# A change to a kernel

A Trainium2 kernel in raw Bass. Each change is traced through the code before it is run; then its result is given, and at the end why.

## The inputs

From the reference program:

~~~python
kernel_name = 'mk_gnn_preln_d1_gnn_r8_b86b4c'
_drawn_inputs = setup_inputs
def setup_inputs(seed: int=0):
    np.random.seed(seed)
    _w = jnp.asarray
    def _rec_inputs():
        import jax
        import jax.numpy as jnp
        _gk = jax.random.key(seed)
        x = -0.000202 + 1 * jax.random.normal(jax.random.fold_in(_gk, 1), (12500, 64), jnp.float32)
        src = jax.random.randint(jax.random.fold_in(_gk, 2), (400000,), 0, 12500, jnp.int32)
        dst = jax.random.randint(jax.random.fold_in(_gk, 3), (400000,), 0, 12500, jnp.int32)
        _o = jnp.argsort(dst, stable=True)
        src = src[_o]
        dst = dst[_o]
        return (x, src, dst)
    x, src, dst = _rec_inputs()
    def _L0_gnn_setup():
        import jax, jax.numpy as jnp
        import numpy as np
        N = 12500
        E = 150000
        D = 64
        L = 3
        key = jax.random.key(seed)
        ks = jax.random.split(key, 8)
        s = 1.0 / np.float32(np.sqrt(D))
        x = jax.random.normal(ks[0], (N, D), jnp.float32)
        edge_index = jax.random.randint(ks[1], (2, E), 0, N, dtype=jnp.int32)
        W1 = jax.random.normal(ks[2], (L, D, D), jnp.float32) * s
        b1 = jnp.zeros((L, D), jnp.float32)
        W2 = jax.random.normal(ks[3], (L, D, D), jnp.float32) * s
        b2 = jnp.zeros((L, D), jnp.float32)
        Wf = jax.random.normal(ks[4], (D, D), jnp.float32) * s
        bf = jnp.zeros((D,), jnp.float32)
        return {'x': x, 'edge_index': edge_index, 'W1': W1, 'b1': b1, 'W2': W2, 'b2': b2, 'Wf': Wf, 'bf': bf}
    _L0_gnn_all = _L0_gnn_setup()
    _L0_gnn_in = {k: v for k, v in _L0_gnn_all.items() if k in ('W1', 'b1', 'W2', 'b2', 'Wf', 'bf')}
    del _L0_gnn_all
    return {'x': x, 'src': src, 'dst': dst, 'L0_gnn_W1': _L0_gnn_in['W1'], 'L0_gnn_b1': _L0_gnn_in['b1'], 'L0_gnn_W2': _L0_gnn_in['W2'], 'L0_gnn_b2': _L0_gnn_in['b2'], 'L0_gnn_Wf': _L0_gnn_in['Wf'], 'L0_gnn_bf': _L0_gnn_in['bf']}
def setup_inputs(seed=0):
    import zlib
    import numpy as np
    out = dict(_drawn_inputs(seed))
    spreads = {'L0_gnn_b1': (0.0, 0.1), 'L0_gnn_b2': (0.0, 0.1), 'L0_gnn_bf': (0.0, 2.0)}
    factors = {'x': 119.276}
    for name, (base, spread) in spreads.items():
        noise = np.random.default_rng([zlib.crc32(name.encode()), seed]).standard_normal(out[name].shape)
        drawn = base * np.exp(spread * noise) if base else spread * noise
        out[name] = jnp.asarray(drawn.astype(out[name].dtype))
    for name, factor in factors.items():
        out[name] = (out[name] * factor).astype(out[name].dtype)
    return out
~~~

## The kernel

This version passes the check below. Parts that the changes do not touch are left out, as marked.

~~~python
from contextlib import ExitStack
import numpy as np
import concourse.bass as bass
from concourse import mybir
from concourse.alu_op_type import AluOpType as ALU
F32, F16, F8 = mybir.dt.float32, mybir.dt.float16, mybir.dt.float8e4
I32, U16, U8 = mybir.dt.int32, mybir.dt.uint16, mybir.dt.uint8
ACT = mybir.ActivationFunctionType
AX = mybir.AxisListType
ds = bass.ds
P = 128
N, D, L, E = 12500, 64, 3, 400000
# ... lines 13 to 15 left out
HALF = NP // 2
# ... lines 17 to 19 left out
HI = 32
# ... lines 21 to 29 left out
EP = 125
EC = E // EP
FAN = EC // GRAN
LAST_START = (E - WIN) // GRAN
KG = 7
# ... lines 35 to 38 left out
WEIGHT_UNIT = 2.0 ** -6
NIBBLE = 16
BUILD = WT
# ... lines 42 to 45 left out
QW = P // QN
# ... lines 47 to 49 left out
COLS = 2 * WORDS + 1
# ... lines 51 to 53 left out
NB = 448
SBB = 4
SBC = NB * SBB
SBH = SBC // 2
SBT = SBC // P
SB = NP // SBC
CK = 7
CH = KT // CK
RING = 4
ROUND = 2
ROUNDS = CH // ROUND
UNITS = ROUNDS * SB
AHEAD = KG + 1
FUSED = BUILD - AHEAD
RING0 = 3
# ... lines 69 to 74 stand in the diff
EARLY_PEAKS = {1: 2 * (SB - 2), 2: 2 * (SB - 1)}
SCALED = 2.0 ** 10
SCALED_LIMIT = 2.0 ** 15
# ... lines 78 to 81 left out
def gnn_kernel(nc, x, src, dst, W1, b1, W2, b2, Wf, bf, out):
    ctx = ExitStack()
    with ctx:
        def sb(name, shape, dt):
            return ctx.enter_context(nc.sbuf_tensor(name, shape, dt))
# ... lines 87 to 97 left out
        hT = sb("hT", [P, HALF], F32)
# ... lines 99 to 102 left out
        Wfs = sb("Wfs", [D, D], F32)
        W1b = sb("W1b", [P, L, P], F32)
        W2b = sb("W2b", [P, L, P], F32)
        Wfb = sb("Wfb", [P, P], F32)
        b1s = sb("b1s", [P, L], F32)
        b2s = sb("b2s", [P, L], F32)
        b2row = sb("b2row", [P, L, D], F32)
        bfrow = sb("bfrow", [P, D], F32)
        ident = sb("ident", [P, P], F32)
        ident16 = sb("ident16", [P, P], F16)
        ones = sb("ones", [P, P], F32)
# ... lines 114 to 121 left out
        stat = sb("stat", [P, 4, KT], F32)
        peak = sb("peak", [P, BUILD], F32)
        scal = sb("scal", [P, L, 8], F32)
        good = sb("good", [P, 4], F32)
        fits = sb("fits", [P, L, 2], F32)
        good_i = sb("good_i", [1, 1], I32)
        row_edges = sb("row_edges", [P, BUILD * QN, QW], F16)
        key_now = sb("key_now", [P, 2, 2, P // 2, 2], F16)
        keys_row = sb("keys_row", [P, 2, WIN], F16)
# ... lines 131 to 136 stand in the diff
            size = {F32: 4, I32: 4, F16: 2, U16: 2, U8: 1}[dt]
            n = size * int(np.prod(shape))
            assert at % 4 == 0 and at + n <= ARENA
            v = arena[0:rows, at:at + n].bitcast(dt)
            if len(shape) == 2:
                v = v.rearrange("p (a b) -> p a b", a=shape[0])
            if len(shape) == 3:
                v = v.rearrange("p (a b c) -> p a b c", a=shape[0], b=shape[1])
            return v, at + n
        dst_t, at = view(0, [EC], I32, EP)
        src_t, at = view(at, [EC], I32, EP)
        pk, at = view(at, [FAN, 2 * GRAN], I32, EP)
        e1, at = view(at, [EC], I32, EP)
        e2, at = view(at, [EC], I32, EP)
        shift, at = view(at, [EP], F32, EP)
        firsts, at = view(at, [FAN], F32, EP)
        e4, at = view(at, [EC], I32, EP)
        halves_seen, at = view(at, [KT, 6], F32)
# ... lines 155 to 161 left out
        step = parts[:].rearrange("p k c -> p (k c)").bitcast(F32)
# ... lines 163 to 167 left out
        hot_r, at = view(0, [SLOTS, HW, P], F16)
        hot_c, at = view(at, [SLOTS, HW, CPITCH], F16)
        stage, at = view(at, [2, HBYTES // 2], U16)
        ctile, build_end = view(at, [2, HBYTES], U8)
        acc_high, at = view(build_end, [SB, 2, NB], F32)
        ring0, at = view(at, [RING0, CK * SBH], U8)
        spread, at = view(at, [WIDE, 2, CK * SBH], U8)
        win, at = view(at, [WR, 2 * WIN], I32)
# ... lines 176 to 179 left out
        win_keys = win_half[:, :, :, 2 * GRAN:4 * GRAN].rearrange("p t c (j g) -> p t j c g", j=2)
        hot_c8 = hot_c.rearrange("p h c w -> p (h c w)").bitcast(F8).rearrange(
# ... lines 182 to 188 stand in the diff
        ring_last, at = view(at, [CK * SBH], U8)
        assert at <= build_end
# ... lines 191 to 193 left out
        def kept_sums(st, b):
            return acc_low[:, st, b, :] if b < 2 else acc_high[:, st, b - 2, :]
        tile_h, at = view(0, [D], F32)
        tile_agg, at = view(at, [D], F32)
        tile_x, at = view(at, [D], F32)
        tile_z, at = view(at, [D], F32)
        tile_hn, at = view(at, [D], F32)
        tile_m, at = view(at, [D], F32)
        zT_g, at = view(at, [P], F32, D)
        uT_g, at = view(at, [P], F32, D)
        hT_g, at = view(at, [P], F32, D)
        vT_g, at = view(at, [P], F32, D)
        e_dst, at = view(at, [1], I32)
        e_src, at = view(at, [1], I32)
        e_to, at = view(at, [1], I32)
        e_srcf, at = view(at, [1], F32)
        e_seen, at = view(at, [1], F32)
        e_msg, at = view(at, [D], F32)
        e_agg, at = view(at, [D], F32)
        e_diag, at = view(at, [P], F32)
        e_same, at = view(at, [P], F32)
        e_before, at = view(at, [P], F32)
        below, at = view(at, [P], F32)
        ps = ctx.enter_context(nc.psum_tensor("ps", [P, 8, 512], F32))
        s = {n: sem(n) for n in (
# ... lines 219 to 222 left out
            "norm_made", "rows_relative", "keys_turned", "keys_kept", "cols_made", "rows_made", "hots_made",
            "batch_multiplied", "batch_kept", "counts_turned",
# ... lines 225 to 232 stand in the diff
            "tensor", "scalar", "vector", "loaded", "stored", "zeros_made", "agg_cleared", "below_made")}
        es = [{n: sem(f"edges_{n}_{l}") for n in (
            "dst_loaded", "src_loaded", "messages", "sums", "vector", "tensor", "added")} for l in range(L)]
# ... lines 236 to 245 left out
        def wait_alone(eng, semaphore, value):
            eng.wait_ge(semaphore, value)
            if not isinstance(value, int):
                eng.sem_inc(passed[{"SP": "sync", "Activation": "scalar", "PE": "tensor", "Pool": "gpsimd"}[eng.engine.name]], 1)
# ... lines 250 to 258 left out
        def general(eng, tile, edges):
            eng.wait_ge(s["verdict"], 1)
            fine = eng.value_load(good_i[0:1, 0:1], min_val=0, max_val=1)
            with eng.If(fine < 1):
                for l in range(-1, L):
# ... lines 264 to 267 left out
                    if edges is not None and l < L - 1:
# ... lines 269 to 271 left out
        key_bank = ps[:, 3, :].bitcast(F16)[:, 0:KINDS * P].rearrange("p (j c) -> p j c", j=KINDS)
        def product(quarter):
# ... lines 274 to 279 stand in the diff
                return (0, 1)
            return (n // 2,) if n % 2 == 0 and 2 <= n // 2 < CH else ()
        def unit_of(j):
            return j - AHEAD if j >= AHEAD else -1
        def chunks_before(g):
            return UNITS * ROUND + g * CH
        TAIL_UNITS = UNITS - FUSED
# ... lines 287 to 293 left out
        def _(sp):
# ... lines 295 to 361 left out
            def load_stretch(sbase, l):
                g = sbase + (l - 1) * SB
                for c in range(CH):
                    if c >= RING:
                        wait_alone(sp, s["counts_unpacked"], chunks_before(g) + c - RING + 1)
                    elif not isinstance(g, int):
                        before = max(k for k in range(CH) if k % RING == c % RING)
# ... lines 369 to 391 left out
            def store_out(st):
                sp.wait_ge(s["out_made"], 2 * (st + 1))
                for piece in range(len(X_PIECES)):
                    to, frm = stretch_rows(out, st, piece, out_t)
# ... lines 396 to 408 left out
            def tile(l, i):
# ... lines 410 to 416 left out
                before = tiles_before("vector", l, i)
# ... lines 418 to 437 left out
        def _(pool):
# ... lines 439 to 456 left out
            nc.gpsimd.tensor_scalar(node_less[:], node_less[:], 1.0, -0.5, ALU.mult, ALU.add).then_inc(s["constants_made"], 1)
            nc.gpsimd.tensor_scalar(row_base[:], row_base[:], -HI * HROWS / RK_UNIT, 0.0, ALU.mult, ALU.add).then_inc(
                s["constants_made"], 1)
            nc.gpsimd.tensor_scalar(row_iota[:], row_iota[:], 1.0 / RK_UNIT, 0.0, ALU.mult, ALU.add).then_inc(
# ... lines 461 to 464 left out
            nc.gpsimd.tensor_copy(ident16[:], ident[:]).then_inc(s["constants_made"], 1)
# ... lines 466 to 478 left out
                    windows_gathered[t % WR], 16)
            def share_peak(l):
# ... lines 481 to 489 stand in the diff
                pool.wait_ge(s["keys_kept"], k // 2 + 1)
                pool.wait_ge(s["cols_made"], k + 1)
                nc.gpsimd.tensor_tensor(pairs, pairs,
                                        weight_now[:, h * HW:(h + 1) * HW].unsqueeze(2).to_broadcast([P, HW, WORDS // 2]),
                                        ALU.mult).then_inc(s["hots_made"], 1)
            for t in range(WR):
                gather(t)
            for k in range(BUILD * HG):
# ... lines 498 to 512 stand in the diff
            def edges(l):
                if l == 0:
                    nc.gpsimd.affine_select(out=below, in_=ones[:], compare_op=ALU.is_gt, fill=0.0, base=0,
                                            pattern=[[-1, P]], channel_multiplier=1).then_inc(gs["below_made"], 1)
                with pool.Fori(0, EDGE_CHUNKS) as c:
# ... lines 518 to 528 left out
        def _(dve):
# ... lines 530 to 535 left out
            def node_steps(n):
                places = range(n * KG, (n + 1) * KG)
                for run in ([p for p in places if p < EVENS], [p for p in places if p >= EVENS]):
                    if run:
                        a, b = run[0], run[-1] + 1
                        last = v.tensor_scalar(step[0:EP, a * P:b * P], nodes[:, 0:(b - a) * P], float(2 * P * pair_at(a)), tops,
# ... lines 542 to 570 left out
            for t, loaded, count in zip(BOTH, ("x_even_loaded", "x_odd_loaded"), (32, 16)):
                dve.wait_ge(s[loaded], count)
                for k in range(t.start, t.stop):
                    last = v.bn_stats(halves_seen[:, k, :], msg[:, k, :])
# ... lines 575 to 614 left out
            def keep_message(m):
                n = min(MB, HALF_T - m * MB)
                dve.wait_ge(s["message0_done"], m + 1)
                to = halves[:, m * MB:m * MB + n, :, :]
# ... lines 619 to 656 left out
                v.tensor_scalar(c[5], c[4], SCALED, None, ALU.mult).then_inc(s["scale_made"], 1)
# ... lines 658 to 663 left out
            def check_scale(l):
                dve.wait_ge(s["peak_found"], BLOCKS + l * 2 * SB)
                link(v.tensor_reduce(fits[:, l, 0:1], peak[:, EARLY_PEAKS[l]:2 * SB], AX.X, ALU.max), dve)
                link(v.tensor_scalar(fits[:, l, 1:2], fits[:, l, 0:1], scal[:, l, 5:6], SCALED_LIMIT, ALU.mult, ALU.is_le), dve)
            def unpack_tail(n):
                u, c = n // ROUND, n % ROUND
                dve.wait_ge(round_loaded[n % RING0], 16 * (n // RING0 + 1))
                if c == 0 and u > FUSED:
                    dve.wait_ge(s["counts_used"], u - FUSED)
                else:
                    dve.wait_ge(s["sums_done"], SBB * u)
                packed = ring0[:, n % RING0, :].bitcast(U16)
                v.tensor_scalar(spread[:, n % WIDE, 0, :].bitcast(U16), packed, 0x0F0F, None, ALU.bitwise_and)
                v.tensor_scalar(spread[:, n % WIDE, 1, :].bitcast(U16), packed, 4, 0x0F0F, ALU.logical_shift_right,
                                ALU.bitwise_and).then_inc(s["counts_unpacked"], 1)
            def unpack(sbase, l, c, after):
                g = sbase + (l - 1) * SB + after
                dve.wait_ge(counts_loaded[c % RING], (g * SLOT_LOADS[c % RING] + c // RING + 1) * 16)
                if c >= WIDE:
                    dve.wait_ge(s["counts_used"], used_before(g) + c - WIDE + 1)
                elif c == WIDE - 1:
                    dve.wait_ge(s["sums_done"], (UNITS + g) * SBB)
                else:
                    dve.wait_ge(s["counts_used"], used_before(g))
                packed = ring(c % RING).bitcast(U16)
                v.tensor_scalar(spread[:, c % WIDE, 0, :].bitcast(U16), packed, 0x0F0F, None, ALU.bitwise_and)
                v.tensor_scalar(spread[:, c % WIDE, 1, :].bitcast(U16), packed, 4, 0x0F0F, ALU.logical_shift_right,
# ... lines 691 to 707 stand in the diff
                bank = ps[:, 6 + w, 0:n * P].rearrange("p (k w d) -> p k w d", w=2, d=D)
                dve.wait_ge(s["m_done"], g * 2 + w + 1)
                if l < L - 1:
                    to = halves[:, ds(i * 7 + first, n), :, :]
                    v.tensor_tensor(to, bank, b2row[:, l + 1:l + 2, :].unsqueeze(1).to_broadcast([P, n, 2, D]),
                                    ALU.add).then_inc(s["m_kept"], 1)
                    dve.wait_ge(s["m_kept"], g * 2 + w + 1)
                    v.tensor_reduce(peak[:, ds(i * 2 + w, 1)], to, AX.XYZ, ALU.max,
                                    apply_absolute_value=True).then_inc(s["peak_found"], 1)
                else:
# ... lines 718 to 724 stand in the diff
                    v.tensor_tensor(to, to, old, ALU.add).then_inc(s["out_made"], 1)
            def stretch(l, i, before, last=False):
                read_sums(*before)
                first = before[0] < l
# ... lines 729 to 731 left out
                    finish(0, SB - 2, 1)
                    lower_parts(1, 4)
# ... lines 734 to 739 stand in the diff
                        finish(*before, c - 8)
                        if last and c == 9 and l < L - 1:
                            find_peak(l + 1, BLOCKS + l * 2 * SB + EARLY_PEAKS[l + 1], EARLY_PEAKS[l + 1])
# ... lines 743 to 746 left out
                    if last and l < L - 1 and c >= 11:
# ... lines 748 to 755 left out
            for k in range(BUILD * HG):
# ... lines 757 to 769 left out
                if k >= 3 and k % 2 == 1 and k // 2 - 1 < BLOCKS:
                    keep_message(k // 2 - 1)
                if k == SCALE_AT - 1:
                    find_peak(0, BLOCKS, BLOCKS)
                if k == SCALE_AT:
                    dve.wait_ge(s["peak_turned"], 1)
                    v.tensor_reduce(scal[0:1, 0, 7:8], ps[0:1, 2, 0:P], AX.X, ALU.max).then_inc(s["peak_row"], 1)
                if k == SCALE_AT + 1:
# ... lines 778 to 783 stand in the diff
            unpack_tail(ROUND * FUSED + 1)
            unpack_tail(ROUND * FUSED + 2)
            for i in range(SB):
# ... lines 787 to 792 stand in the diff
                    finish(0, i - 2, 1)
                if i < SB - 1:
                    unpack_tail(n + 2)
            find_peak(1, BLOCKS + EARLY_PEAKS[1], EARLY_PEAKS[1])
# ... lines 797 to 800 left out
            for l in range(1, L):
# ... lines 802 to 804 left out
                with dve.Fori(1, SB - 1) as i:
                    stretch(l, i, (l, i - 1))
                stretch(l, SB - 1, (l, SB - 2), True)
# ... lines 808 to 813 stand in the diff
            link(v.tensor_scalar(good[:, 2:3], good[:, 2:3], float(E), None, ALU.is_equal), dve)
            link(v.tensor_scalar(good[:, 3:4], good[:, 3:4], float(P), None, ALU.is_equal), dve)
            v.tensor_tensor(good_i[:], good[0:1, 2:3], good[0:1, 3:4], ALU.mult).then_inc(s["verdict"], 1)
            def tile(l, i):
                if l == -1 and isinstance(i, int):
# ... lines 819 to 823 left out
                else:
                    v.tensor_tensor(tile_z, tile_h, tile_agg, ALU.add).then_inc(gs["vector"], 1)
                if 0 <= l < L - 1:
                    dve.wait_ge(gs["tensor"], pe_before + 4)
                    v.tensor_tensor(tile_hn, ps[:, 3, 0:D], b2row[:, l, :], ALU.add).then_inc(gs["vector"], 1)
                dve.wait_ge(gs["tensor"], pe_before + TILE_SIGNALS["tensor"][l + 1])
                if l < L - 1:
                    v.tensor_tensor(tile_m, ps[:, 5, 0:D], b2row[:, l + 1, :], ALU.add).then_inc(gs["vector"], 1)
                else:
                    n = TAIL if isinstance(i, int) else P
                    v.tensor_tensor(tile_m[0:n], ps[0:n, 5, 0:D], bfrow[0:n], ALU.add).then_inc(gs["vector"], 1)
                    dve.wait_ge(gs["vector"], tiles_before("vector", l, i) + 2)
                    v.tensor_tensor(tile_m[0:n], tile_m[0:n], tile_x[0:n], ALU.add).then_inc(gs["vector"], 1)
# ... lines 837 to 857 left out
        def _(act):
            a = nc.scalar
            weights = [(W1s[0:D], W1.rearrange("l k m -> k l m")), (W1s[D:P], W1.rearrange("l k m -> k l m")),
# ... lines 861 to 867 left out
            for to, frm in weights:
                if to.ndim == 3 and to.shape[0] == P and frm.ndim == 2:
                    to = to.rearrange("p l d -> p (l d)")
# ... lines 871 to 873 left out
            def count_fans(n):
# ... lines 875 to 878 left out
                for k in range(KG):
                    a.activation(sign_out[:, n % 2, k, :], fan(n)[:, k, 0:FAN], ACT.Sign, scale=-1.0,
                                 bias=node_less[:, n * KG + k:n * KG + k + 1], accum_out=signs[:, n * KG + k:n * KG + k + 1])
# ... lines 882 to 886 left out
            def make_h0(m):
                for k in range(2 * MB * m, min(2 * MB * (m + 1), KT)):
                    last = a.activation(stacked_h0[:, k // 2, k % 2, :], msg[:, k, :], ACT.Relu, scale=stat[:, 2, k:k + 1],
                                        bias=stat[:, 0, k:k + 1])
                last.then_inc(s["h0_made"], 1)
            def relate_rows(t):
# ... lines 893 to 896 left out
                a.activation(by_units(rk_now[:]), win_row[:, t % WR, :, :], ACT.Identity, scale=1.0 / RK_UNIT,
                             bias=row_base[:, t:t + 1]).then_inc(s["rows_relative"], 1)
            def keep_keys(t, u):
# ... lines 900 to 905 left out
                a.copy(weight_now[:, u * P // 2:(u + 1) * P // 2], key_bank[:, 2, u * P // 2:(u + 1) * P // 2]).then_inc(
# ... lines 907 to 912 left out
            def keep_h0(m):
                n = min(MB, HALF_T - m * MB) * P
                act.wait_ge(s["h0_turned"], m + 1)
                a.copy(hT[:, m * MB * P:m * MB * P + n], ps[:, 1, 0:n]).then_inc(s["h0_kept"], 1)
            make_h0(1)
            def keep_batch(q):
# ... lines 919 to 922 left out
                to = stage[:, h % 2, :].rearrange("p (m g two) -> p g m two", g=HI, two=2)[:, q % 2 * QW:(q % 2 + 1) * QW, :, :]
                a.activation(to, product(q)[:, :, 0:2 * LP].rearrange("p c (m two) -> p c m two", two=2), ACT.Copy,
                             scale=1.0 / WEIGHT_UNIT)
                a.activation(row_edges[:, q, :], product(q)[:, :, COLS - 1], ACT.Copy).then_inc(s["batch_kept"], 1)
            def keep_sums(u, b, bank):
# ... lines 928 to 934 stand in the diff
                    if n < CH - ROUND:
                        act.wait_ge(s["sums_done"], SBB * (FUSED + 1))
                    else:
                        act.wait_ge(s["sums_done"], SBB * UNITS)
                    act.wait_ge(s["m_kept"], 2 * (n // ROUND + 1))
                if l == 2:
                    last = SB - 1
                    if n < CH - 1:
                        act.wait_ge(s["counts_used"], used_before(last) + n + 1)
                    else:
                        act.wait_ge(s["sums_done"], (UNITS + SB) * SBB)
                    if n >= EARLY[l]:
                        act.wait_ge(s["m_kept"], 2 * l * SB)
                a.activation(parts[:, t, 0:D], msg[:, t, :], ACT.Copy, scale=scal[:, l, 5:6]).then_inc(s["upper_made"], 1)
            for k in range(BUILD * HG):
# ... lines 950 to 957 left out
                if k % 2 == 0 and k // 2 < BLOCKS:
                    if k // 2 + 2 < BLOCKS:
# ... lines 960 to 963 left out
                if k % 2 == 1 and k // 2 < BLOCKS:
                    m, n = k // 2, min(MB, HALF_T - k // 2 * MB) * P
# ... lines 966 to 971 stand in the diff
                for n in parts_at(k):
                    if n == 0:
                        act.wait_ge(s["message_kept"], BLOCKS)
# ... lines 975 to 1001 stand in the diff
            for n in range(EARLY[1]):
                upper_parts(1, n)
# ... lines 1004 to 1007 left out
            with act.Fori(1, SB - 1) as i:
                epilogue(1, i)
            act.wait_ge(s["scale_made"], 3)
# ... lines 1011 to 1019 left out
            def tile(l, i):
# ... lines 1021 to 1023 left out
                a.copy(zT_g, ps[0:D, 0, 0:P]).then_inc(gs["scalar"], 1)
                if l >= 0:
                    act.wait_ge(gs["tensor"], pe_before + 2)
                    a.activation(uT_g, ps[0:D, 1, 0:P], relu, bias=b1s[0:D, l:l + 1]).then_inc(gs["scalar"], 1)
# ... lines 1028 to 1034 left out
        def _(pe):
# ... lines 1036 to 1040 left out
            for n in range(GROUPS):
# ... lines 1042 to 1044 left out
                for k in range(KG):
                    c = (n * KG + k) * P
                    last = t.matmul(fan(n)[:, k, 0:FAN + 1], step[0:EP, c:c + P], rises, start=True, stop=True)
# ... lines 1048 to 1050 left out
            def turn_keys(n):
# ... lines 1052 to 1056 left out
                for j in range(2):
                    last = t.transpose(key_bank[:, 1 + j, :], keys_row[:, j, :], ident16[:])
# ... lines 1059 to 1061 left out
            def turn_h0(m):
# ... lines 1063 to 1065 left out
                for c in range(min(MB, HALF_T - m * MB)):
                    last = t.transpose(ps[:, 1, c * P:(c + 1) * P],
                                       stacked_h0[:, MB * m + c, :, :].rearrange("p w d -> p (w d)"), ident[:])
                last.then_inc(s["h0_turned"], 1)
            def multiply_group(k):
# ... lines 1071 to 1073 left out
                for q in (2 * k, 2 * k + 1):
                    if q >= PSLOTS:
                        pe.wait_ge(s["batch_kept"], q - PSLOTS + 1)
                    for c in range(QW):
                        w = q % 2 * QW + c
                        last = t.matmul(product(q)[:, c, 0:COLS], hot_r[:, slot, w, :], hot_c8[:, slot, w, 0:COLS], start=True,
                                        stop=True)
                    last.then_inc(s["batch_multiplied"], 1)
            def make_hidden(m):
# ... lines 1083 to 1085 left out
                else:
                    pe.wait_ge(s["hidden0_kept"], m)
                pe.wait_ge(s["h0_kept"], m + 1)
                t.matmul(ps[:, 0, 0:n], W1b[:, 0, :], hT[:, m * MB * P:m * MB * P + n], start=True, stop=True).then_inc(
                    s["hidden0_done"], 1)
            def make_message(m):
                pe.wait_ge(s["hidden0_kept"], m + 1)
                if m:
                    pe.wait_ge(s["message_kept"], m)
                for c in range(min(MB, HALF_T - m * MB)):
                    last = t.matmul(ps[:, 2, c * P:(c + 1) * P], uS[:, c * P:(c + 1) * P], W2b[:, 0, :], start=True, stop=True)
                last.then_inc(s["message0_done"], 1)
            def add_kept(u, b, bank):
                t.matmul(ps[:, bank, 0:NB], ident[:], kept_sums(u % SB, b), start=True, stop=False)
            def multiply_chunk(u, c, b, bank, stop):
# ... lines 1101 to 1107 stand in the diff
                if b == 0:
                    pe.wait_ge(s["parts_made"], ROUND * (u // SB + 1))
                if SBB * u + b >= 2:
                    pe.wait_ge(s["sums_kept"], SBB * u + b - 1)
                else:
                    pe.wait_ge(s["hidden0_kept"], BLOCKS)
                if u >= SB:
                    add_kept(u, b, b % 2)
                for c in range(ROUND):
# ... lines 1117 to 1124 stand in the diff
                multiply_group(k)
                if k == SCALE_AT:
                    pe.wait_ge(s["peak_row"], 1)
                    t.matmul(ps[:, 2, P:P + 1], ones[0:1, :], scal[0:1, 0, 7:8], start=True, stop=True).then_inc(
                        s["peak_spread"], 1)
                if k % 2 == 0 and k // 2 < BLOCKS:
                    turn_h0(k // 2)
                if k % 2 == 1 and k // 2 < BLOCKS:
                    make_hidden(k // 2)
                if k % 2 == 0 and 1 <= k // 2 <= BLOCKS:
                    make_message(k // 2 - 1)
                if h == 1 and j < BUILD - 1:
                    turn_keys(j + 1)
                if unit_of(j) >= 0:
                    add_bank(unit_of(j), h)
# ... lines 1140 to 1168 stand in the diff
                    if l == 0 and g:
                        pe.wait_ge(s["m_kept"], 2 * (g - 1) + w + 1)
                    first, tiles = FINISH[w]
                    for k in range(tiles):
                        c = (first + k) * P
                        last = t.matmul(ps[:, 6 + w, k * P:(k + 1) * P], frm[:, c:c + P], weights, start=True, stop=True)
                    last.then_inc(s["m_done"], 1)
            def multiply_stretch(l, i, before):
                g = i + l * SB
                for c in range(CH):
                    wait_alone(pe, s["counts_unpacked"], chunks_before(g - SB) + c + 1)
                    if isinstance(i, int):
# ... lines 1181 to 1191 stand in the diff
                        if stop:
                            last.then_inc(s["sums_done"], 1)
# ... lines 1194 to 1223 stand in the diff
                    multiply_stretch(l, i, (l, i - 1))
            for n in range(8):
                mlp_stage(L - 1, SB - 1, n)
            def tile(l, i):
                act_before = tiles_before("scalar", l, i)
                wait_alone(pe, gs["vector"], tiles_before("vector", l, i) + 1)
                t.transpose(ps[0:D, 0, 0:P], tile_z, ident[:]).then_inc(gs["tensor"], 1)
# ... lines 1231 to 1244 left out
                else:
                    t.matmul(ps[:, 5, 0:D], h, Wfs[:], start=True, stop=True).then_inc(gs["tensor"], 1)
            def edges(l):
                with pe.Fori(0, EDGE_CHUNKS) as c:
                    wait_alone(pe, es[l]["vector"], c * 7 + 2)
                    t.matmul(ps[:, 6, 0:P], ones[:], e_diag, start=True, stop=True).then_inc(es[l]["tensor"], 1)
# ... lines 1251 to 1270 left out
~~~

## The check

Each version is built for the chip and then run in the instruction-level simulator with its race detector on. The run must end, and the outputs must be finite and agree with the reference within bounds. A version can fail by a data race, a semaphore race, a deadlock, NaN or inf, wrong values, a read of memory that it has not written, or a refusal by the build. The simulator fills memory that was never written with NaN and refuses most reads of bytes that still belong to an earlier tile. The race detector takes semaphore waits and drains, with what follows from them, as order. Queue order serves between TensorE's matmuls and transposes, except in the row-tile case below; on another engine it does not order a compute instruction's write after an earlier compute instruction's read, whatever the distance. It also counts as data races, when nothing orders them, two engines on one PSUM bank and 32-partition quadrant, reads included; two matmuls from different row tiles of one tiling mode into one bank and quadrant; and two Pool instructions in which different Q7 cores both read or both write the same 16 partitions, the cores being counted from each operand's start partition. A wait on an engine's compute instruction covers its earlier compute instructions. Most reads of SBUF or PSUM bytes last written under another tensor's name are refused, padding included.

## Change 1, to the kernel above

~~~diff
--- before.py
+++ after.py
@@ -69,6 +69,7 @@
 MB = 4
 BLOCKS = -(-HALF_T // MB)
 FINISH = [(0, 4), (4, 3)]
+BANKS = (0, 2, 1, 3)
 WIDE = 2
 SLOT_LOADS = [len(range(s, CH, RING)) for s in range(RING)]
 EARLY = {1: CH - 4, 2: CH - 2}
@@ -131,6 +132,8 @@
         weight_now = sb("weight_now", [P, P], I32)
         rk_now = sb("rk_now", [P, WIN], F16)
         uS = sb("uS", [P, MB * P], F32)
+        b1_next = sb("b1_next", [P, L], F32)
+        bf_last = sb("bf_last", [P, D], F32)
         ARENA = 108032
         arena = sb("arena", [P, ARENA], U8)
         def view(at, shape, dt, rows=P):
@@ -182,7 +185,6 @@
             "p (h c b) -> p h c b", h=SLOTS, c=HW)
         zP, at = view(0, [SBC], F32)
         U, at = view(at, [SBH], F32)
-        hN, at = view(at, [SBH], F32)
         V, at = view(at, [SBH], F32)
         x_t, at = view(at, [SBT, D], F32)
         out_t, at = view(at, [SBT, D], F32)
@@ -225,8 +227,8 @@
                         "counts_stored_0", "counts_stored_1",
             "hidden0_done", "hidden0_kept", "message0_done", "message_kept",
             "peak_found", "peak_made", "peak_shared", "peak_turned", "peak_row", "peak_spread", "scale_made", "upper_made", "parts_made",
-            "low_unpacked", "counts_unpacked", "counts_used", "sums_kept", "sums_done", "sums_read", "u_done", "u_kept", "h_done", "h_kept", "h_saved",
-            "v_done", "v_kept", "m_done", "m_kept", "x_again", "out_done", "out_made", "out_read", "out_stored",
+            "low_unpacked", "counts_unpacked", "counts_used", "sums_kept", "sums_done", "sums_read", "u_done", "u_added", "u_kept", "own_done", "own_kept", "v_kept",
+            "weights_turned", "weights_copied", "weights_multiplied", "weights_fused", "m_done", "m_kept", "x_again", "out_done", "out_made", "out_read", "out_stored",
             "good_made", "good_shared", "verdict",
         )}
         gs = {n: sem("general_" + n) for n in (
@@ -274,6 +276,7 @@
             bank = 4 + 2 * (quarter % PSLOTS)
             return ps[:, bank:bank + 2, :].rearrange("p two n -> p (two n)").rearrange("p (c n) -> p c n", n=PITCH)
         SCALE_AT = 2 * BLOCKS + 2
+        FUSE_AT = SCALE_AT + 10
         def parts_at(k):
             n = k - SCALE_AT
             if n == 2:
@@ -481,9 +484,6 @@
                 pool.wait_ge(s["peak_made"], l + 1)
                 nc.gpsimd.partition_all_reduce(scal[:, l, 1:2], scal[:, l, 0:1], P, bass.bass_isa.ReduceOp.max).then_inc(
                     s["peak_shared"], 1)
-            def save_h(l, i):
-                pool.wait_ge(s["h_kept"], (i + l * SB) * 2 + 2)
-                nc.gpsimd.tensor_copy(hT[:, ds(i * SBH, SBH)], hN).then_inc(s["h_saved"], 1)
             def weigh(k):
                 h = k % HG
                 pairs = hot_c[:, k % SLOTS, :, 0:WORDS].bitcast(I32)
@@ -498,15 +498,8 @@
                 weigh(k)
                 if k % HG == 2 and k // HG + WR < WT:
                     gather(k // HG + WR)
-            with pool.Fori(0, SB - 2) as i:
-                save_h(0, i)
             share_peak(1)
-            save_h(0, SB - 2)
-            save_h(0, SB - 1)
-            with pool.Fori(0, SB - 1) as i:
-                save_h(1, i)
             share_peak(2)
-            save_h(1, SB - 1)
             pool.wait_ge(s["good_made"], 1)
             nc.gpsimd.partition_all_reduce(good[:, 2:4], good[:, 0:2], P, bass.bass_isa.ReduceOp.add).then_inc(
                 s["good_shared"], 1)
@@ -691,17 +684,26 @@
                                 ALU.bitwise_and).then_inc(s["counts_unpacked"], 1)
             def read_sums(l, i):
                 g = i + l * SB
-                for b in range(SBB):
-                    dve.wait_ge(s["sums_done"], (UNITS - SB + g) * SBB + b + 1)
-                    if l and b == 0:
-                        dve.wait_ge(s["h_saved"], l * SB)
+                for n, b in enumerate(BANKS):
+                    dve.wait_ge(s["sums_done"], (UNITS - SB + g) * SBB + n + 1)
                     cols = slice(b * NB, (b + 1) * NB)
-                    own = slice(b // 2 * D, b // 2 * D + D)
-                    other = slice(D - b // 2 * D, P - b // 2 * D)
-                    v.tensor_scalar(zP[other, cols], ps[other, b, 0:NB], scal[other, l, 6:7], None, ALU.mult)
-                    v.scalar_tensor_tensor(zP[own, cols], ps[own, b, 0:NB], scal[own, l, 6:7],
-                                           hT[own, ds(i * SBH + b % 2 * NB, NB)], ALU.mult,
-                                           ALU.add).then_inc(s["sums_read"], 1)
+                    if l == 0:
+                        if i == 0:
+                            dve.wait_ge(s["sums_kept"], SBB * (UNITS - SB))
+                        v.scalar_tensor_tensor(zP[:, cols], ps[:, b, 0:NB], scal[:, 0, 6:7], kept_sums(i, b), ALU.mult,
+                                               ALU.add).then_inc(s["sums_read"], 1)
+                    else:
+                        v.tensor_scalar(zP[:, cols], ps[:, b, 0:NB], scal[:, l, 6:7], None, ALU.mult).then_inc(
+                            s["sums_read"], 1)
+            def add_own(l, i, b):
+                g = i + l * SB
+                if l:
+                    dve.wait_ge(s["own_kept"], 2 * l * SB)
+                else:
+                    dve.wait_ge(s["hidden0_kept"], BLOCKS)
+                dve.wait_ge(s["u_done"], g * 2 + b + 1)
+                v.tensor_tensor(U[:, b * NB:(b + 1) * NB], ps[:, 4 + b, 0:NB], hT[:, ds(i * SBH + b * NB, NB)],
+                                ALU.add).then_inc(s["u_added"], 1)
             def finish(l, i, w):
                 g = i + l * SB
                 first, n = FINISH[w]
@@ -718,7 +720,7 @@
                     to, old = (a.rearrange("p (k w) d -> p k w d", w=2)[:, first:first + n, :, :] for a in (out_t, x_t))
                     if w == 0 and not (isinstance(i, int) and i == 0):
                         dve.wait_ge(s["out_stored"], 48 * i)
-                    v.tensor_tensor(to, bank, bfrow[:].unsqueeze(1).unsqueeze(1).to_broadcast([P, n, 2, D]),
+                    v.tensor_tensor(to, bank, bf_last[:].unsqueeze(1).unsqueeze(1).to_broadcast([P, n, 2, D]),
                                     ALU.add).then_inc(s["m_kept"], 1)
                     dve.wait_ge(s["m_kept"], g * 2 + w + 1)
                     dve.wait_ge(s["x_again"], 48 * i + 48)
@@ -734,6 +736,8 @@
                 for c in range(1, CH):
                     if not (l == 1 and first and c == 1):
                         unpack(i, l, c, 0)
+                    if c in (2, 3):
+                        add_own(*before, c - 2)
                     if l == 1 and first and c + 4 < EARLY[1] + 2:
                         lower_parts(1, c + 4)
                     if c in (8, 9):
@@ -778,6 +782,10 @@
                     make_scale(0)
                 for n in parts_at(k - 2):
                     lower_parts(0, n)
+                if k == FUSE_AT + 2:
+                    dve.wait_ge(s["weights_fused"], 1)
+                    v.tensor_tensor(bf_last[:], bfrow[:], ps[:, 2, 3 * P + L:3 * P + L + D], ALU.add).then_inc(
+                        s["weights_fused"], 1)
             for k in range(BUILD * HG - LAG, BUILD * HG):
                 turn_counts(k)
             unpack_tail(ROUND * FUSED)
@@ -787,6 +795,8 @@
                 n = ROUND * (UNITS - SB + i)
                 if i:
                     read_sums(0, i - 1)
+                    add_own(0, i - 1, 0)
+                    add_own(0, i - 1, 1)
                 unpack_tail(n + 1)
                 if i >= 2:
                     finish(0, i - 2, 0)
@@ -808,6 +818,8 @@
             link(v.tensor_tensor(good[:, 1:2], good[:, 1:2], fits[:, 1, 1:2], ALU.mult), dve)
             v.tensor_tensor(good[:, 1:2], good[:, 1:2], fits[:, 2, 1:2], ALU.mult).then_inc(s["good_made"], 1)
             read_sums(L - 1, SB - 1)
+            add_own(L - 1, SB - 1, 0)
+            add_own(L - 1, SB - 1, 1)
             finish(L - 1, SB - 1, 0)
             finish(L - 1, SB - 1, 1)
             dve.wait_ge(s["good_shared"], 1)
@@ -928,7 +940,19 @@
                 act.wait_ge(s["sums_done"], SBB * u + b + 1)
                 if u < SB and b < 2:
                     act.wait_ge(s["parts_made"], ROUND * (u + 1))
-                a.activation(kept_sums(u % SB, b), ps[:, bank, 0:NB], ACT.Copy).then_inc(s["sums_kept"], 1)
+                a.activation(kept_sums(u % SB, b), ps[:, bank, 0:NB], ACT.Copy,
+                             scale=scal[:, 0, 6:7] if u >= UNITS - 2 * SB else 1.0).then_inc(s["sums_kept"], 1)
+            def copy_weights():
+                act.wait_ge(s["weights_turned"], 1)
+                a.copy(uS[:, 0:3 * P], ps[:, 2, 0:3 * P])
+                a.activation(uS[0:D, 3 * P:4 * P], ones[0:D, :], ACT.Copy, scale=b2s[0:D, L - 1:L]).then_inc(
+                    s["weights_copied"], 1)
+            def keep_weights():
+                act.wait_ge(s["weights_multiplied"], 1)
+                for l in range(L - 1):
+                    a.copy(W1b[:, l + 1, :], ps[:, 2, l * P:(l + 1) * P])
+                    a.activation(b1_next[:, l:l + 1], ps[:, 2, 3 * P + l:3 * P + l + 1], ACT.Identity, bias=b1s[:, l + 1:l + 2])
+                a.copy(Wfb[:], ps[:, 2, (L - 1) * P:L * P]).then_inc(s["weights_fused"], 1)
             def upper_parts(l, n):
                 t = slice(n * CK, (n + 1) * CK)
                 if l == 1:
@@ -966,6 +990,7 @@
                     act.wait_ge(s["hidden0_done"], m + 1)
                     if m:
                         act.wait_ge(s["message0_done"], m)
+                    a.activation(hT[:, m * MB * P:m * MB * P + n], ps[:, 0, 0:n], ACT.Identity, bias=b1s[:, 0:1])
                     a.activation(uS[:, 0:n], ps[:, 0, 0:n], ACT.Relu, bias=b1s[:, 0:1]).then_inc(s["hidden0_kept"], 1)
                 if h in (1, 3) and j < BUILD - 1:
                     keep_keys(j + 1, h // 2)
@@ -975,27 +1000,25 @@
                         act.wait_ge(s["scale_made"], 1)
                         act.wait_ge(s["h0_stored"], 48)
                     upper_parts(0, n)
+                if k == FUSE_AT:
+                    copy_weights()
+                if k == FUSE_AT + 1:
+                    keep_weights()
             keep_sums(FUSED - 1, SBB - 1, (SBB - 1) % 2)
             for b in range(SBB):
                 keep_sums(FUSED, b, b)
             def epilogue(l, i):
                 g = i + l * SB
                 for b in range(2):
-                    act.wait_ge(s["u_done"], g * 2 + b + 1)
-                    a.activation(U[:, b * NB:(b + 1) * NB], ps[:, 4 + b, 0:NB], ACT.Relu,
-                                 bias=b1s[:, l:l + 1]).then_inc(s["u_kept"], 1)
-                for b in range(2):
-                    act.wait_ge(s["h_done"], g * 2 + b + 1)
-                    if b == 0 and l < L - 1 and not (isinstance(i, int) and g == 0):
-                        act.wait_ge(s["h_saved"], g)
-                    if b == 0 and l == L - 1:
-                        act.wait_ge(s["h_saved"], (L - 1) * SB)
-                    a.activation(hN[:, b * NB:(b + 1) * NB], ps[:, 4 + b, 0:NB], ACT.Identity,
-                                 bias=b2s[:, l:l + 1]).then_inc(s["h_kept"], 1)
+                    cols = slice(b * NB, (b + 1) * NB)
+                    act.wait_ge(s["u_added"], g * 2 + b + 1)
+                    a.activation(U[:, cols], U[:, cols], ACT.Relu).then_inc(s["u_kept"], 1)
                 for b in range(2 if l < L - 1 else 0):
-                    act.wait_ge(s["v_done"], g * 2 + b + 1)
+                    act.wait_ge(s["own_done"], g * 2 + b + 1)
+                    a.activation(hT[:, ds(i * SBH + b * NB, NB)], ps[:, 4 + b, 0:NB], ACT.Identity,
+                                 bias=b1_next[:, l:l + 1]).then_inc(s["own_kept"], 1)
                     a.activation(V[:, b * NB:(b + 1) * NB], ps[:, 4 + b, 0:NB], ACT.Relu,
-                                 bias=b1s[:, l + 1:l + 2]).then_inc(s["v_kept"], 1)
+                                 bias=b1_next[:, l:l + 1]).then_inc(s["v_kept"], 1)
             for i in range(SB - 1):
                 epilogue(0, i)
             act.wait_ge(s["scale_made"], 2)
@@ -1101,7 +1124,7 @@
                 for k in range(CK):
                     at = k * SBH + b % 2 * NB
                     last = t.matmul(ps[:, bank, 0:NB], parts[:, (ROUND * (u // SB) + c) * CK + k, :],
-                                    spread[:, c, b // 2, at:at + NB].bitcast(F8), start=u < SB and c == 0 and k == 0,
+                                    spread[:, c, b // 2, at:at + NB].bitcast(F8), start=(u < SB or u >= UNITS - SB) and c == 0 and k == 0,
                                     stop=stop and k == CK - 1)
                 return last
             def add_bank(u, b):
@@ -1117,8 +1140,26 @@
                     pe.wait_ge(s["low_unpacked" if b < 2 else "counts_unpacked"], ROUND * u + c + 1)
                     last = multiply_chunk(u, c, b, b % 2, c == ROUND - 1)
                 last.then_inc(s["sums_done"], 1)
+            def turn_weights():
+                pe.wait_ge(s["scale_made"], 1)
+                for l in range(L):
+                    last = t.transpose(ps[:, 2, l * P:(l + 1) * P], W2b[:, l, :], ident[:])
+                last.then_inc(s["weights_turned"], 1)
+            def multiply_weights():
+                pe.wait_ge(s["weights_copied"], 1)
+                for l in range(L):
+                    later = W1b[:, l + 1, :] if l < L - 1 else Wfb[:]
+                    t.matmul(ps[:, 2, l * P:(l + 1) * P], uS[:, l * P:(l + 1) * P], later, start=True, stop=True)
+                    if l < L - 1:
+                        t.matmul(ps[:, 2, 3 * P + l:3 * P + l + 1], later, b2s[:, l:l + 1], start=True, stop=True)
+                t.matmul(ps[:, 2, 3 * P + L:3 * P + L + D], uS[0:D, 3 * P:4 * P], Wfs[:], start=True, stop=True).then_inc(
+                    s["weights_multiplied"], 1)
             for k in range(BUILD * HG):
                 j, h = k // HG, k % HG
+                if k == FUSE_AT:
+                    turn_weights()
+                if k == FUSE_AT + 1:
+                    multiply_weights()
                 if k == SCALE_AT:
                     pe.wait_ge(s["peak_made"], 1)
                     t.matmul(ps[0:1, 2, 0:P], scal[:, 0, 0:1], ident[:], start=True, stop=True).then_inc(s["peak_turned"], 1)
@@ -1140,29 +1181,27 @@
             def mlp_stage(l, i, n):
                 g = i + l * SB
                 final = l == L - 1
-                steps = ["u0", "u1", "h", "v", "m0", "m1"] if not final else ["u0", "u1", "h", "", "m0", "m1"]
+                steps = ["u0", "u1", "own", "", "m0", "m1"] if not final else ["u0", "u1", "", "", "m0", "m1"]
                 if n >= len(steps) or not steps[n]:
                     return
                 kind = steps[n][0]
                 if kind == "u":
                     b = int(steps[n][1])
-                    wait_alone(pe, s["sums_read"], g * SBB + b + 3)
+                    wait_alone(pe, s["sums_read"], g * SBB + 2 * b + 2)
                     for w in range(2):
                         cols = slice((2 * w + b) * NB, (2 * w + b + 1) * NB)
                         last = t.matmul(ps[w * D:(w + 1) * D, 4 + b, 0:NB], W1s[:, l, :], zP[:, cols], start=True, stop=True)
                     last.then_inc(s["u_done"], 1)
-                elif kind in "hv":
-                    frm, w, ready, done = {"h": (U, W2b[:, l, :], "u_kept", "h_done"),
-                                           "v": (hN, None if final else W1b[:, l + 1, :], "h_kept", "v_done")}[kind]
+                elif kind == "o":
                     for b in range(2):
-                        wait_alone(pe, s[ready], g * 2 + b + 1)
-                        t.matmul(ps[:, 4 + b, 0:NB], w, frm[:, b * NB:(b + 1) * NB], start=True, stop=True).then_inc(
-                            s[done], 1)
+                        wait_alone(pe, s["u_kept"], g * 2 + b + 1)
+                        t.matmul(ps[:, 4 + b, 0:NB], W1b[:, l + 1, :], U[:, b * NB:(b + 1) * NB], start=True,
+                                 stop=True).then_inc(s["own_done"], 1)
                 else:
                     w = int(steps[n][1])
                     if final:
-                        frm, weights = hN, Wfb[:]
-                        pe.wait_ge(s["h_kept"], (g + 1) * 2)
+                        frm, weights = U, Wfb[:]
+                        pe.wait_ge(s["u_kept"], (g + 1) * 2)
                     else:
                         frm, weights = V, W2b[:, l + 1, :]
                         pe.wait_ge(s["v_kept"], (g + 1) * 2)
@@ -1181,11 +1220,11 @@
                         pe.wait_ge(s["parts_made"], l * CH + c + 1)
                     steps = [(k, b) for k in range(CK) for b in range(SBB)]
                     if c in (0, CH - 1):
-                        steps.sort(key=lambda step: step[1])
+                        steps.sort(key=lambda step: BANKS.index(step[1]))
                     for k, b in steps:
                         start, stop = c == 0 and k == 0, c == CH - 1 and k == CK - 1
                         if start:
-                            wait_alone(pe, s["sums_read"], g * SBB + b + 1 - SBB)
+                            wait_alone(pe, s["sums_read"], g * SBB + BANKS.index(b) + 1 - SBB)
                         at = k * SBH + b % 2 * NB
                         last = t.matmul(ps[:, b, 0:NB], parts[:, c * CK + k, :],
                                         spread[:, c % WIDE, b // 2, at:at + NB].bitcast(F8), start=start, stop=stop)
@@ -1194,30 +1233,32 @@
                     if c < CH - 1:
                         last.then_inc(s["counts_used"], 1)
                     mlp_stage(*before, c)
-            MLP_AT = {1: (0,), 2: (1,), 3: (2,), 5: (3,), 7: (4, 5)}
+            MLP_AT = {2: (0, 1), 4: (2,), 7: (4, 5)}
+            pe.wait_ge(s["weights_fused"], 2)
             for u in range(FUSED, UNITS):
                 i = u - (UNITS - SB)
+                banks = range(SBB) if i < 0 else BANKS
                 for c in range(ROUND):
                     pe.wait_ge(s["counts_unpacked"], ROUND * u + c + 1)
                     if c == 0 and u % SB == 0:
                         pe.wait_ge(s["parts_made"], ROUND * (u // SB + 1))
-                    for b in range(SBB):
+                    for n, b in enumerate(banks):
                         if c == 0:
-                            if u == FUSED:
+                            if i < 0:
                                 pe.wait_ge(s["sums_kept"], SBB * FUSED if b < 2 else SBB * (FUSED - 1))
-                            elif i <= 0:
+                                add_kept(u, b, b)
+                            elif i == 0:
                                 pe.wait_ge(s["sums_kept"], SBB * FUSED + b + 1)
                             else:
-                                pe.wait_ge(s["sums_read"], SBB * (i - 1) + b + 1)
-                            add_kept(u, b, b)
+                                pe.wait_ge(s["sums_read"], SBB * (i - 1) + n + 1)
                         last = multiply_chunk(u, c, b, b, c == ROUND - 1)
                         if c == ROUND - 1:
                             last.then_inc(s["sums_done"], 1)
-                        elif b == SBB - 1:
+                        elif n == SBB - 1:
                             last.then_inc(s["counts_used"], 1)
                         if i >= 1:
-                            for n in MLP_AT.get(c * SBB + b + 1, ()):
-                                mlp_stage(0, i - 1, n)
+                            for later in MLP_AT.get(c * SBB + n + 1, ()):
+                                mlp_stage(0, i - 1, later)
             for l in range(1, L):
                 multiply_stretch(l, 0, (l - 1, SB - 1))
                 with pe.Fori(1, SB) as i:
~~~

### Trace

**1. The diff, hunk by hunk.**
- `BANKS = (0, 2, 1, 3)`; new `b1_next` [P,3] and `bf_last` [P,64].
- `hN` leaves the arena; `V`, `x_t`, `out_t`, `ring_last` move down 3584 B.
- Semaphores: `h_*` and `v_done` go; `u_added`, `own_*` and four `weights_*` come. `FUSE_AT` is added.
- Pool: `save_h` is removed.
- DVE: `read_sums` follows `BANKS` and adds `kept_sums` in layer 0; `add_own` writes U; `bf_last` is made at `FUSE_AT + 2` and used by the final `finish`.
- ACT: `keep_sums` scales late units; `copy_weights` and `keep_weights` use bank 2, `uS`, `W1b`, `Wfb`; `hT` gets bank 0 plus b1; the epilogue is rewritten.
- PE: a new `start` condition, weight products, "own" stage, bank order, `MLP_AT`.

**2. Constants.** 98 tiles give CH=14, ROUNDS=7, SB=7, UNITS=49, BLOCKS=13, so SCALE_AT=28, FUSE_AT=38. The unprinted WT, and so BUILD, follows from the tail: `unpack_tail(ROUND * FUSED + 2)` must precede n+1=85, so FUSED=41, BUILD=49.

**3. Algebra.** Own term in layer 0: `hT` = h0·W1+b1. U = relu(agg·W1 + `hT`). Next own term: (U·W2+b2)·W1' + b1' = U·(W2·W1') + `b1_next`. `turn_weights` puts W2ᵀ in bank 2; `uS` as stationary operand gives W2·later. `later` against `b2s[:, l:l+1]` gives the bias column. Ones times b2, against `Wfs`, gives b2·Wf in every row. Columns end at 384+3+64=451, below 512. Each `start=True` clears bits, not finished data. The algebra holds.

**4. Bank 2 and uS at k=38 to 40.** Does an earlier user remain? `make_message(12)` runs at k=26; DVE's scale reads end in `scale_made`, and PE waits for 1. ACT overwrites `uS` after `weights_turned`, which covers PE's earlier reads. PE overwrites bank 2 after `weights_copied`; ACT reads after `weights_multiplied`, DVE after `weights_fused` 1, PE's tail after 2. In the build, `add_bank` uses b%2, keys bank 3, products 4 to 7. No collision appears. ACT's Copy with a pointer scale is legal by ScalarE's scale operand.

**5. Can that chain lock?** PE k=39 waits for the end of ACT k=38, whose printed needs are PE work through k=38; ACT k=39 needs PE's multiply at the head of k=39; DVE stops only at k=40. Parts for PE's units 0 and 1 come by DVE k=32, and the `parts_made` 4 that ACT's `keep_sums` of unit 1 waits for by DVE k=36. No printed edge closes a cycle; some waits are left out.

**6. Loaded weights.** PE newly reads `b2s`, `Wfs` early, and DVE reads `bfrow`. The load waits are left out. ACT, which heads the list of loads, already reads `b1s` by then; the printed lines cannot show a missing wait.

**7. hT in place.** ACT waits `hidden0_done` m+1, so PE has read the block. The increment sits on the later ReLU and covers the Identity write. `add_own(0, ...)` waits `hidden0_kept` 13.

**8. Kept sums and scale.** u>=35 is stored scaled; u=35..41 are the seven slots used by u=42..48. Unit 41 still adds the unscaled unit 34. Units 42..48 start with `start=True` and no `add_kept`; DVE computes ps·scale + kept. At i=0 DVE waits `sums_kept` 168 = 42·4. Neither double scaling nor a missing addend results.

**9. Are kept bytes overwritten before DVE reads them?** The `acc_low` view is left out; its size per stretch, 3584 B, equals one stretch of `halves`, which `finish(0, i)` writes. Queue order would not cover that DVE write after a DVE read. The finish waits for `m_done`; PE's u1 waited for `sums_read` g·4+4, and m follows. That wait closes it. For st=6 the read precedes `finish(0, 6)` in the same way.

**10. Bank order.** Layer 0, i=1: PE takes n=0..3 as banks 0,2,1,3, waiting `sums_read` 1,2,3,4. i=0 waits `sums_kept` 165,167,166,168. In `multiply_stretch` g=7, `sums_read` is 25..28, matching stretch 6. Chunks 0 and 13 are sorted by `BANKS.index`. Stage u0 waits 2 reads, banks 0 and 2, columns `(2 * w + 0) * NB`; u1 waits 4.

**11. U and banks 4, 5.** u matmul, `u_done`, DVE `add_own`, `u_added`, ACT ReLU, `u_kept`, PE own matmul, `own_done`, ACT reads for `hT` and V, `v_kept`, PE m. The next u is queued behind m, so bank 4+b is free. The next `add_own` waits for that u's `u_done`, after PE's reads of U. In the final layer m waits for `u_kept` (g+1)·2, which covers both bank and U. The first u over product banks follows `sums_kept` 168, after ACT's batch reads.

**12. hT across layers.** `add_own(1, 0, 0)` waits `own_kept` 14, layer 2 waits 28; layers 0 and 1 give 14 each. ACT rewrites block b only after `own_done`, which follows `u_added` for b. V is rewritten after `own_done`, queued behind the old m matmuls. Dropped `h_saved` waits guarded only Pool's copy.

**13. Deadlock in layer 0.** i=1: DVE reads four banks, then waits for `u_done` 1 and 2. PE needs `counts_unpacked` for chunk 86, done by the prior `unpack_tail(n + 2)`, then runs u0 and u1 after bank n=1. Own, at index 4, needs `u_kept` from ACT, which follows DVE's `add_own`. c=1 needs DVE's `unpack_tail(n + 1)`, after `add_own`. m at 7 needs `finish` of i-2, reachable. The last trip, i=6, is the same.

**14. Deadlock in later stretches.** DVE c=2: unpack needs chunk 0 used, `add_own` 0 needs u0 after chunk 0. c=3 needs chunk 1 used, then u1. PE's own stage after chunk 2 waits for both; DVE c=3 needs only chunk 1 used. At (1,0) ACT first makes ten upper parts, needing `m_kept` up to 10, reachable. In (1,6) ACT's `counts_used` waits come after `epilogue(1, 5)`. The explicit final `add_own` pair precedes `finish`, matching PE's last u0, u1, m0, m1.

**15. Bias, arena, space.** `bf_last`'s reads follow `m_done`, itself after PE's wait `weights_fused` 2. `ring_last` now spans 21504..27776, still in the build area; its load wait is left out. SBUF grows by about 300 B; the total cannot be formed.

**16. Weighing.** The riskiest new access is DVE's read of `kept_sums(i, b)` before `finish(0, i)` may overwrite it; `wait_alone(pe, s["sums_read"], g * SBB + 2 * b + 2)` with `m_done` closes it. No printed line gives a fault; the doubts left are unseen load waits and total space. The forecast is that the check will be passed.

Verdict before the run: it passes the check (chance of passing: 79 in 100).

### Result

The version passed the check. It also gave the right result on a Trainium2 chip.

## Why change 1 passed

A near version failed with a data race:

~~~text
PsumBankConflict: PSUM bank conflict (core 0): DVE READ(ps) and the earlier Activation READ(ps) both use PSUM bank 2, partitions 0-31, and nothing orders them: the earlier instruction is Activation instruction #454 and engine DVE is only synchronized with Activation instructions through #444.
Prior Instruction I-6864 : ACT TensorCopy out=[dt.float32@W1b_set+256:[[384, 128], [1, 128]]] in=[dt.float32@ps_set+1152:[[4096, 128], [1, 128]]] 
[cut]
~~~

From that version to this one:

~~~diff
--- before.py
+++ after.py
@@ -784,5 +784,5 @@
                     lower_parts(0, n)
                 if k == FUSE_AT + 2:
-                    dve.wait_ge(s["weights_multiplied"], 1)
+                    dve.wait_ge(s["weights_fused"], 1)
                     v.tensor_tensor(bf_last[:], bfrow[:], ps[:, 2, 3 * P + L:3 * P + L + D], ALU.add).then_inc(
                         s["weights_fused"], 1)
~~~

The easiest break is PSUM bank 2 in the weight fusion. When PE has raised `weights_multiplied`, two engines read that bank. ACT runs `keep_weights`, copying the products and the two bias columns. DVE adds `ps[:, 2, 3 * P + L:3 * P + L + D]` to `bfrow`. Their columns are disjoint, but the check and the PSUM page count reads by two engines on one bank and quadrant as a conflict.

`dve.wait_ge(s["weights_fused"], 1)` keeps them apart. ACT increments that semaphore on its last copy, into `Wfb`, and a wait on a compute instruction covers the engine's earlier compute instructions.

The near version waited for `weights_multiplied` instead, which proves that PE has written, not that ACT has read. Its message names Activation instruction #454, while DVE was ordered with Activation only through #444. The prior instruction reads `ps_set+1152`, which is bank 2, column 128, and writes `W1b_set+256`: the copy `a.copy(W1b[:, l + 1, :], ps[:, 2, l * P:(l + 1) * P])` at l=1. The DVE reader is likely the `bf_last` addition, as that is the line whose wait differs. The collision was not run on a chip in the near version; the PSUM page measured that such read pairs raise an error and mostly return wrong data.

The trace in hindsight. The forecast was right. Step 4 decided it: "DVE after `weights_fused` 1" is exactly the order whose loss made the near version race. Step 16 ranked the read of `kept_sums(i, b)` as riskiest, while the near run shows bank 2 failing; the bank 2 closure was already in step 4.

Steps 5, 6, 9 and 15 rested partly on left-out lines: waits, the loads of `b2s`, `Wfs` and `bfrow`, the `acc_low` view, and the load wait of `ring_last`. The pass settles these doubts for the simulator, space included, and the chip gave the right result as run.

To carry over. When a change lets ACT and DVE both read results that TensorE left in one PSUM bank, check that one reader waits for the other's last read; a wait on the matmul alone does not separate them, even on disjoint columns.
